# A change to a kernel

A Trainium2 kernel in Tile for eight cores. Each change is traced through the code before it is run; then its result is given, and at the end why.

## The inputs

From the reference program:

~~~python
kernel_name = 'mk_adj_preln_d2_adj_512_a450c2'
def setup_float32(seed: int = 0):
    np.random.seed(seed)
    _w = jnp.asarray
    def _rec_inputs():
        import jax
        import jax.numpy as jnp
        _gk = jax.random.key(0)
        x = -0.0002928 + 1 * jax.random.normal(jax.random.fold_in(_gk, 1), (128, 128, 512), jnp.float32)
        _a = jax.random.bernoulli(jax.random.fold_in(_gk, 2), 0.03125, (128, 128, 128))
        _a = jnp.logical_or(_a, jnp.swapaxes(_a, -1, -2))
        _a = jnp.logical_or(_a, jnp.eye(128, dtype=bool))
        _af = _a.astype(jnp.float32)
        _af = _af * jax.random.uniform(jax.random.fold_in(_gk, 3), (128, 128, 128), jnp.float32, 0.05, 1)
        adj = _af
        _nm = jnp.ones((128, 128), dtype=bool)
        nodemask = jnp.where(_nm, 1.0, 0.0).astype(jnp.float32)
        return x, adj, nodemask
    x, adj, nodemask = _rec_inputs()
    def _L0_gnn_setup():
        import jax, jax.numpy as jnp
        import numpy as np
        B, N, DIN, DOUT, K = (4, 2048, 512, 512, 3)
        key = jax.random.key(0)
        ks = jax.random.split(key, 8)
        X = jax.random.normal(ks[0], (B, N, DIN), dtype=jnp.float32)
        A = jax.random.uniform(ks[1], (B, N, N), dtype=jnp.float32)
        Wv = jax.random.normal(ks[2], (DIN, DOUT), dtype=jnp.float32) * 0.02
        bv = jax.random.normal(ks[3], (DOUT,), dtype=jnp.float32) * 0.02
        aw = jax.random.normal(ks[4], (2 * DOUT, 1), dtype=jnp.float32) * 0.05
        ab = jax.random.normal(ks[5], (1,), dtype=jnp.float32) * 0.05
        Wk = jax.random.normal(ks[6], (K, DIN, DOUT), dtype=jnp.float32) * 0.02
        bk = jax.random.normal(ks[7], (K, DOUT), dtype=jnp.float32) * 0.02
        return {'X': X, 'A': A, 'Wv': Wv, 'bv': bv, 'aw': aw, 'ab': ab, 'Wk': Wk, 'bk': bk}
    _L0_gnn_all = _L0_gnn_setup()
    _L0_gnn_in = {k: v for k, v in _L0_gnn_all.items() if k in ('Wv', 'bv', 'aw', 'ab', 'Wk', 'bk', )}
    del _L0_gnn_all
    def _L1_gnn_setup():
        import jax, jax.numpy as jnp
        import numpy as np
        B, N, IN_DIM, ATT_DIM = (2, 8192, 512, 512)
        key = jax.random.key(0)
        k1, k2, k3, k4 = jax.random.split(key, 4)
        X = jax.random.normal(k1, (B, N, IN_DIM), dtype=jnp.float32)
        adj = jax.random.uniform(k2, (B, N, N), dtype=jnp.float32)
        mask = jnp.ones((B, N), dtype=jnp.float32)
        Wqk = jax.random.normal(k3, (IN_DIM, 2 * ATT_DIM), dtype=jnp.float32) / np.sqrt(IN_DIM)
        Wv = jax.random.normal(k4, (IN_DIM, IN_DIM), dtype=jnp.float32) / np.sqrt(IN_DIM)
        return {'X': X, 'adj': adj, 'mask': mask, 'Wqk': Wqk, 'Wv': Wv}
    _L1_gnn_all = _L1_gnn_setup()
    _L1_gnn_in = {k: v for k, v in _L1_gnn_all.items() if k in ('Wqk', 'Wv', )}
    del _L1_gnn_all
    return {
        "x": x,
        "adj": adj,
        "nodemask": nodemask,
        "L0_gnn_Wv": _L0_gnn_in["Wv"],
        "L0_gnn_bv": _L0_gnn_in["bv"],
        "L0_gnn_aw": _L0_gnn_in["aw"],
        "L0_gnn_ab": _L0_gnn_in["ab"],
        "L0_gnn_Wk": _L0_gnn_in["Wk"],
        "L0_gnn_bk": _L0_gnn_in["bk"],
        "L1_gnn_Wqk": _L1_gnn_in["Wqk"],
        "L1_gnn_Wv": _L1_gnn_in["Wv"],
    }
def setup_inputs():
    return {k: jnp.asarray(v).astype(jnp.bfloat16) for k, v in setup_float32(0).items()}
~~~

## The kernel

This version passes the check below.

~~~python
from contextlib import ExitStack
from concourse import bass, mybir
from concourse.libnrt import ArmIdentity, PhysicalAddress, get_dma_mask_from_physical
from concourse.masks import make_identity
BF = mybir.dt.bfloat16
F32 = mybir.dt.float32
ALU = mybir.AluOpType
ACT = mybir.ActivationFunctionType
AX = mybir.AxisListType
ET = mybir.EngineType
NB = 16
D = 512
KC = D // 128
LN_EPS = 1e-5
INV_SCALE = 1.0 / (512.0 ** 0.5)
GN = 2
GROUPS = [(2 * i, 2) for i in range(7)] + [(14, 1), (15, 1)]
WAVES = [(2 * i, 2, 0, D) for i in range(5)] + [(10, 1, 0, D), (11, 1, 0, D)] + [
    (b, 1, h * D // 2, (h + 1) * D // 2) for b in range(12, 16) for h in range(2)]
DRAM_WAVES = 2
def input_shard_spec():
    c = ("core_a", "core_b", "hbm")
    return {
        "x": (c, None, None),
        "adj": (c, None, None),
        "nodemask": (c, None),
    }
def _phys_by_logical():
    phys = {}
    for k in range(512):
        a = ArmIdentity(k, n=512)
        phys[(a.node_id_4, a.logical)] = a.pa.phys
    return phys
class St:
    pass
def kernel(tc, ins, outs):
    nc = tc.nc
    x_d, adj_d, mask_d = ins["x"], ins["adj"], ins["nodemask"]
    out_d = outs[0]
    NG = len(GROUPS)
    with ExitStack() as es:
        def pool(name, bufs, **kw):
            return es.enter_context(tc.tile_pool(name=name, bufs=bufs, **kw))
        const = pool("const", 1)
        work = pool("work", 2)
        accp = pool("acc", 4, space=bass.MemoryType.PSUM)
        trp = pool("trp", 2, space=bass.MemoryType.PSUM)
        smp = pool("smp", 2, space=bass.MemoryType.PSUM)
        dpool = pool("dland", 1, space=bass.MemoryType.DRAM)
        recv = [const.tile([128, 7, n, c1 - c0_], BF, name=f"recv{i}") if i >= DRAM_WAVES else
                dpool.tile([7, n, 128, D], BF, name=f"recv{i}") for i, (s, n, c0_, c1) in enumerate(WAVES)]
        Mt = const.tile([128, KC, 8, 64], BF, name="Mt")
        cc = es.enter_context(tc.collective(
            replica_groups=[list(range(8))], shared_outs=[r[:] for r in recv] + [Mt[:]], sems=len(WAVES) + 1))
        xt = const.tile([128, NB, D], BF, name="xt")
        adj = const.tile([128, NB, 128], BF, name="adj")
        adjm = const.tile([128, NB, 128], BF, name="adjm")
        maskr = const.tile([GN, NG, 128], BF, name="maskr")
        wk = [const.tile([128, KC, D], BF, name=f"wk{i}") for i in range(3)]
        wv0 = const.tile([128, KC, D], BF, name="wv0")
        wq = const.tile([128, KC, D], BF, name="wq")
        wks = const.tile([64, D], BF, name="wks")
        wv1 = const.tile([128, KC, D], BF, name="wv1")
        rows = const.tile([12, 128], BF, name="rows")
        bk = const.tile([128, 3, D], BF, name="bk")
        abt = const.tile([128, 1], BF, name="abt")
        wview = lambda w: w.rearrange("(k p) c -> p k c", p=128)
        bview = lambda t, a, b: t[a:b, :, :].rearrange("b i d -> i b d")
        sp, aq = nc.sync, nc.scalar
        sp.dma_start(out=xt[:, 0, :], in_=x_d[0, :, :])
        aq.dma_start(out=rows[0:8, :], in_=ins["L0_gnn_aw"][:, :].rearrange("(r c) o -> r (c o)", c=128))
        sp.dma_start(out=xt[:, 1, :], in_=x_d[1, :, :])
        aq.dma_start(out=rows[8:12, :], in_=ins["L0_gnn_bv"][:].rearrange("(r c) -> r c", c=128))
        sp.dma_start(out=wv0[:], in_=wview(ins["L0_gnn_Wv"][:, :]))
        sp.dma_start(out=wk[2][:], in_=wview(ins["L0_gnn_Wk"][2, :, :]))
        aq.dma_start(out=abt[:], in_=ins["L0_gnn_ab"][:].partition_broadcast(128))
        sp.dma_start(out=xt[:, 2:4, :], in_=bview(x_d, 2, 4))
        sp.dma_start(out=wq[:], in_=wview(ins["L1_gnn_Wqk"][:, 0:D]))
        spid = nc.sync.partition_id()
        sp.dma_start(out=wks[:], in_=ins["L1_gnn_Wqk"][bass.ds(spid * 64, 64), D:2 * D])
        sp.dma_start(out=adj[:, 0:4, :], in_=bview(adj_d, 0, 4))
        sp.dma_start(out=wk[1][:], in_=wview(ins["L0_gnn_Wk"][1, :, :]))
        sp.dma_start(out=wk[0][:], in_=wview(ins["L0_gnn_Wk"][0, :, :]))
        sp.dma_start(out=xt[:, 4:6, :], in_=bview(x_d, 4, 6))
        sp.dma_start(out=bk[:], in_=ins["L0_gnn_bk"][:, :].partition_broadcast(128))
        sp.dma_start(out=adjm[:], in_=mask_d[:, :].partition_broadcast(128))
        sp.dma_start(out=adj[:, 4:, :], in_=bview(adj_d, 4, NB))
        sp.dma_start(out=wv1[:], in_=wview(ins["L1_gnn_Wv"][:, :]))
        sp.dma_start(out=xt[:, 6:10, :], in_=bview(x_d, 6, 10))
        sp.dma_start(out=xt[:, 10:NB, :], in_=bview(x_d, 10, NB))
        for g, (s, n) in enumerate(GROUPS):
            sp.dma_start(out=maskr[0:n, g, :], in_=mask_d[s:s + n, :])
        ident = const.tile([128, 128], BF, name="ident")
        make_identity(nc, ident[:])
        mhalf = const.tile([128, 4], F32, name="mhalf")
        nc.gpsimd.memset(mhalf[:], -0.5)
        identf = const.tile([128, 128], F32, name="identf")
        awbv = const.tile([128, 12], BF, name="awbv")
        u = const.tile([128, KC, 2], BF, name="u")
        c0 = const.tile([128, 2], F32, name="c0")
        bsum = const.tile([128, D], F32, name="bsum")
        bs = lambda b: slice(b * 128, (b + 1) * 128)
        def transpose_w(wt, dst, half, evac):
            transpose_ev(dst, half, evac, transpose_mm(wt, half))
        def transpose_mm(wt, half):
            p = accp.tile([128, 2, KC, 128], BF, name="acc")
            for ci in range(2):
                cch = half * 2 + ci
                for k in range(KC):
                    nc.tensor.transpose(p[:, ci, k, :], wt[:, k, cch * 128:(cch + 1) * 128], ident[:])
            return p
        def transpose_ev(dst, half, evac, p):
            evac(dst[:, half * 2:half * 2 + 2, :], p[:].rearrange("p a k c -> p a (k c)"))
        def prep_rows():
            pt = smp.tile([128, 1024], BF, name="sm")
            nc.tensor.transpose(pt[:, 0:12], rows[:, :], ident[0:12, 0:12])
            nc.vector.tensor_copy(awbv[:], pt[:, 0:12])
        def warm(n):
            p = accp.tile([128, D], F32, name="acc")
            for i in range(n):
                nc.tensor.matmul(p[:, 0:128], lhsT=ident[:], rhs=ident[:], start=True, stop=True)
        def prep_u2(wvT):
            bvb = work.tile([128, KC, 128], BF, name="bvb", bufs=1)
            nc.gpsimd.tensor_copy(bvb[:], awbv[:, 8:12].unsqueeze(2).to_broadcast([128, KC, 128]))
            awr = awbv[:, 0:8].rearrange("p (t k) -> p k t", t=2)
            pu = smp.tile([128, D], F32, name="sm")
            for k in range(KC):
                for c in range(KC):
                    nc.tensor.matmul(pu[:, 2 * k:2 * k + 2], lhsT=wvT[:, c, k * 128:(k + 1) * 128], rhs=awr[:, c, :],
                                     start=(c == 0), stop=(c == KC - 1))
            nc.vector.tensor_copy(u[:].rearrange("p k t -> p (k t)"), pu[:, 0:8])
            pc = smp.tile([128, D], F32, name="sm")
            for t in range(2):
                for c in range(KC):
                    nc.tensor.matmul(pc[:, 0:1], lhsT=bvb[:, c, :], rhs=awbv[:, t * 4 + c:t * 4 + c + 1],
                                     start=(t == 0 and c == 0), stop=(t == 1 and c == KC - 1))
            nc.vector.tensor_tensor(c0[:, 0:1], pc[:, 0:1], abt[:], ALU.add)
            nc.vector.tensor_scalar(c0[:, 1:2], c0[:, 0:1], 0.2, None, ALU.mult)
        def prep_wks():
            p = accp.tile([128, KC, 64], BF, name="acc")
            for k in range(KC):
                nc.tensor.transpose(p[:, k, :], wks[:, k * 128:(k + 1) * 128], ident[0:64, 0:64])
            wkT = work.tile([128, KC, 64], BF, name="wksT", bufs=1)
            nc.scalar.copy(wkT[:], p[:])
            return wkT
        def prep_M2(wqT, wkT):
            p = accp.tile([128, KC, 64], F32, name="acc")
            for k in range(KC):
                for a in range(KC):
                    nc.tensor.matmul(p[:, k, :], lhsT=wqT[:, a, k * 128:(k + 1) * 128], rhs=wkT[:, a, :],
                                     start=(a == 0), stop=(a == KC - 1))
            mine = work.tile([128, KC, 64], BF, name="mine", bufs=1)
            nc.scalar.copy(mine[:], p[:])
            sem = cc.sems[len(WAVES)]
            inc = cc.remote_dma_broadcast_einops(Mt[:], mine[:], remote_sem=sem, repeat="R p k c -> S p k R c")
            cc.wait_inc(sem, inc, acquire=[Mt[:]])
        G = [St() for _ in range(NG)]
        for g, (s, n) in enumerate(GROUPS):
            G[g].s, G[g].n = s, n
            G[g].x = [xt[:, s + b, :] for b in range(n)]
            G[g].x1, G[g].t, G[g].xb, G[g].y, G[g].z = [], [], [], [], []
        def st_a(q, b, xin, name):
            if b == 0:
                q.mv = work.tile([128, GN, 2], F32, name=name + "mv")
            q.st = work.tile([128, 6], F32, name=name + "st", bufs=4)
            nc.vector.bn_stats(q.st[:], xin)
        def st_b(q, b):
            nc.vector.bn_aggr(q.mv[:, b, :], q.st[:])
        def ln_stats(q, b, xin, name):
            st_a(q, b, xin, name)
            st_b(q, b)
        def ln_rstd(q, name):
            n = q.n
            q.rstd = work.tile([128, GN], F32, name=name + "rs")
            nc.vector.tensor_scalar(q.rstd[:, 0:n], q.mv[:, 0:n, 1], LN_EPS, None, ALU.add)
            nc.gpsimd.tensor_tensor(q.rstd[:, 0:n], q.rstd[:, 0:n], mhalf[:, 0:n], ALU.pow)
        def ln_norm(q, xin, name):
            hs = []
            for b in range(q.n):
                h = work.tile([128, D], BF, name=name + "h", bufs=4)
                nc.vector.tensor_scalar(h[:], xin[b], q.mv[:, b, 0:1], q.rstd[:, b:b + 1], ALU.subtract, ALU.mult)
                hs.append(h)
            return hs
        def tr(hs, name):
            hT = work.tile([128, KC, GN * 128], BF, name=name + "hT")
            for b in range(len(hs)):
                p = trp.tile([128, KC, 128], BF, name="tr")
                for k in range(KC):
                    nc.tensor.transpose(p[:, k, :], hs[b][:, k * 128:(k + 1) * 128], ident[:])
                nc.scalar.activation(hT[:, :, bs(b)], p[:], ACT.Relu)
            return hT
        def l0_ln1(g):
            q = G[g]
            for b in range(q.n):
                ln_stats(q, b, q.x[b], "a")
            ln_rstd(q, "a")
        def l0_ln2(g):
            G[g].h = ln_norm(G[g], G[g].x, "a")
        def l0_tr(g):
            q = G[g]
            q.hT = []
            for b in range(q.n):
                hT = work.tile([128, KC, 128], BF, name="ahT", bufs=4)
                p = trp.tile([128, KC, 128], BF, name="tr")
                for k in range(KC):
                    nc.tensor.transpose(p[:, k, :], q.h[b][:, k * 128:(k + 1) * 128], ident[:])
                nc.scalar.activation(hT[:], p[:], ACT.Relu)
                q.hT.append(hT)
        def l0_xb(g):
            q = G[g]
            for b in range(q.n):
                xb = work.tile([128, D], F32, name="xb", bufs=4)
                nc.gpsimd.tensor_tensor(xb[:], q.x[b], bsum[:], ALU.add)
                q.xb.append(xb)
        def l0_s(g):
            q = G[g]
            n = q.n
            ps = smp.tile([128, D], F32, name="sm")
            for b in range(n):
                for k in range(KC):
                    nc.tensor.matmul(ps[:, 2 * b:2 * b + 2], lhsT=q.hT[b][:, k, :], rhs=u[:, k, :],
                                     start=(k == 0), stop=(k == KC - 1))
            q.ps = ps
        def l0_s2(g):
            q = G[g]
            n = q.n
            pv = q.ps[:, 0:2 * n].rearrange("p (b t) -> p b t", t=2)
            q.sj = work.tile([128, GN], BF, name="sj")
            nc.vector.tensor_copy(q.sj[:, 0:n], pv[:, :, 0])
            q.si = work.tile([128, 2, GN], F32, name="si")
            nc.vector.tensor_scalar(q.si[:, 0, 0:n], pv[:, :, 1], c0[:, 0:1], None, ALU.add)
            nc.vector.tensor_scalar(q.si[:, 1, 0:n], q.si[:, 0, 0:n], 0.2, None, ALU.mult)
        def l0_pre(g):
            q = G[g]
            n = q.n
            pre = smp.tile([128, 4, 128], F32, name="sm")
            for b in range(n):
                nc.tensor.matmul(pre[:, b, :], lhsT=q.sj[:, b:b + 1].to_broadcast([128, 128]), rhs=ident[:],
                                 start=True, stop=True)
            q.ez = work.tile([128, GN, 128], BF, name="ez")
            q.ez2 = work.tile([128, GN, 128], BF, name="ez2")
            for b in range(n):
                nc.scalar.activation(q.ez[:, b, :], pre[:, b, :], ACT.Exp, bias=q.si[:, 0, b:b + 1])
                nc.scalar.activation(q.ez2[:, b, :], pre[:, b, :], ACT.Exp, bias=q.si[:, 1, b:b + 1], scale=0.2)
        def l0_Ta(g):
            q = G[g]
            nc.vector.tensor_tensor(q.ez[:, 0:q.n, :], q.ez[:, 0:q.n, :], q.ez2[:, 0:q.n, :], ALU.max)
        def l0_Tb(g):
            q = G[g]
            q.al = work.tile([128, GN, 128], BF, name="al")
            q.rs = work.tile([128, GN], F32, name="rs")
            for b in range(q.n):
                nc.vector.tensor_tensor_reduce(q.al[:, b, :], q.ez[:, b, :], adj[:, q.s + b, :], 1.0, 1e-12,
                                               ALU.mult, ALU.add, q.rs[:, b:b + 1])
        def l0_Tc(g):
            q = G[g]
            nc.vector.reciprocal(q.rs[:, 0:q.n], q.rs[:, 0:q.n])
        def l0_Td(g, b):
            q = G[g]
            if b == 0:
                q.T = work.tile([128, GN, 128], BF, name="T")
            if b < q.n:
                nc.vector.tensor_scalar(q.T[:, b, :], q.al[:, b, :], q.rs[:, b:b + 1], None, ALU.mult)
        def l0_T(g):
            l0_Ta(g)
            l0_Tb(g)
            l0_Tc(g)
            l0_Td(g, 0)
            l0_Td(g, 1)
        def l0_TT(g):
            q = G[g]
            ptt = trp.tile([128, KC, 128], BF, name="tr")
            for b in range(q.n):
                nc.tensor.transpose(ptt[:, b, :], q.T[:, b, :], ident[:])
            q.TT = work.tile([128, GN, 128], BF, name="TT")
            nc.scalar.copy(q.TT[:, 0:q.n, :], ptt[:, 0:q.n, :])
        def l0_Y(g, b):
            q = G[g]
            p = accp.tile([128, D], F32, name="acc")
            for k in range(KC):
                nc.tensor.matmul(p[:], lhsT=q.hT[b][:, k, :], rhs=wk[2][:, k, :], start=(k == 0), stop=(k == KC - 1))
            y = work.tile([128, D], BF, name="y", bufs=4)
            nc.scalar.copy(y[:], p[:])
            q.y.append(y)
        def l0_Z(g, b):
            p = accp.tile([128, D], F32, name="acc")
            l0_Zk(g, b, p)
            l0_Zt(g, b, p)
        def l0_Zk(g, b, p, k0=0, k1=KC):
            q = G[g]
            for k in range(k0, k1):
                nc.tensor.matmul(p[:], lhsT=q.hT[b][:, k, :], rhs=wk[1][:, k, :], start=(k == 0), stop=False)
        def l0_Zt(g, b, p):
            q = G[g]
            nc.tensor.matmul(p[:], lhsT=q.TT[:, b, :], rhs=q.y[b][:], start=False, stop=True)
            z = work.tile([128, D], BF, name="z", bufs=4)
            nc.scalar.copy(z[:], p[:])
            q.z.append(z)
        def l0_H(g, b):
            q = G[g]
            p = accp.tile([128, D], F32, name="acc")
            for k in range(KC):
                nc.tensor.matmul(p[:], lhsT=q.hT[b][:, k, :], rhs=wk[0][:, k, :], start=(k == 0), stop=False)
            nc.tensor.matmul(p[:], lhsT=q.TT[:, b, :], rhs=q.z[b][:], start=False, stop=True)
            q.hp = p
        def l0_t(g, b):
            q = G[g]
            p = q.hp
            t = work.tile([128, D], BF, name="t", bufs=3)
            nc.vector.tensor_tensor(t[:], p[:], q.xb[b][:], ALU.add)
            q.t.append(t)
        def l0_x1a(g, b):
            q = G[g]
            x1 = work.tile([128, D], BF, name="x1", bufs=6)
            nc.vector.tensor_tensor(x1[:], q.t[b][:], q.x[b], ALU.max)
            q.x1.append(x1)
        def l0_x1b(g, b):
            st_a(G[g], b, G[g].x1[b][:], "b")
        def l0_x1c(g, b):
            st_b(G[g], b)
        def l0_x1d(g):
            ln_rstd(G[g], "b")
        def l0_x1(g, b):
            l0_x1a(g, b)
            l0_x1b(g, b)
            l0_x1c(g, b)
            if b == G[g].n - 1:
                l0_x1d(g)
        def l1_norm(g):
            G[g].h2 = ln_norm(G[g], [t[:] for t in G[g].x1], "b")
        def l1_tr(g):
            G[g].h2T = tr(G[g].h2, "b")
        def l1_G(g, half):
            q = G[g]
            w = q.n * 128
            if half == 0:
                q.GT = work.tile([128, KC, GN * 128], BF, name="GT")
            p = accp.tile([128, 2, w], F32, name="acc")
            e0 = half * 2
            for e in range(2):
                for k in range(KC):
                    nc.tensor.matmul(p[:, e, :], lhsT=Mt[:, k, 2 * (e0 + e):2 * (e0 + e) + 2, :].rearrange("p r c -> p (r c)"),
                                     rhs=q.h2T[:, k, 0:w], start=(k == 0), stop=(k == KC - 1))
            nc.scalar.copy(q.GT[:, e0:e0 + 2, 0:w], p[:])
        def l1_S(g):
            q = G[g]
            n = q.n
            pS = smp.tile([128, 4, 128], F32, name="sm")
            for b in range(n):
                for e in range(KC):
                    nc.tensor.matmul(pS[:, b, :], lhsT=q.GT[:, e, bs(b)], rhs=q.h2T[:, e, bs(b)],
                                     start=(e == 0), stop=(e == KC - 1))
            sm = work.tile([128, GN, 128], BF, name="sm_")
            q.w = work.tile([128, GN], F32, name="w")
            for b in range(n):
                nc.vector.tensor_tensor_reduce(sm[:, b, :], pS[:, b, :], adjm[:, q.s + b, :], 1.0, 0.0,
                                               ALU.mult, ALU.add, q.w[:, b:b + 1])
        def l1_pw(g):
            q = G[g]
            n = q.n
            pw = smp.tile([128, D], F32, name="sm")
            nc.tensor.transpose(pw[0:n, 0:128], q.w[:, 0:n], identf[:])
            nw = work.tile([GN, 128], F32, name="nw")
            mx = work.tile([GN, 4], F32, name="mx")
            nc.vector.tensor_tensor_reduce(nw[0:n, :], pw[0:n, 0:128], maskr[0:n, g, :], INV_SCALE, -3.0e38,
                                           ALU.mult, ALU.max, mx[0:n, 2:3])
            nc.vector.tensor_scalar(mx[0:n, 0:1], mx[0:n, 2:3], -1.0, None, ALU.mult)
            er = work.tile([GN, 128], F32, name="er")
            nc.scalar.activation(er[0:n, :], nw[0:n, :], ACT.Exp, bias=mx[0:n, 0:1], accum_out=mx[0:n, 1:2])
            q.er, q.mx = er, mx
        def l1_sf(g):
            q = G[g]
            n = q.n
            nc.vector.reciprocal(q.mx[0:n, 3:4], q.mx[0:n, 1:2])
            if n == 1:
                q.dg = q.mx[0:1, 3:4]
            else:
                dg = work.tile([GN, GN], F32, name="dg")
                nc.vector.tensor_scalar(dg[:], identf[0:n, 0:n], q.mx[0:n, 3:4], None, ALU.mult)
                q.dg = dg[:]
        def l1_pp(g):
            q = G[g]
            n = q.n
            pp = smp.tile([128, D], F32, name="sm")
            nc.tensor.matmul(pp[:, 0:n], lhsT=q.er[0:n, :], rhs=q.dg, start=True, stop=True)
            q.p = pp
        def l1_vk(g, b, p, k0, k1):
            q = G[g]
            for k in range(k0, k1):
                nc.tensor.matmul(p[:], lhsT=q.h2T[:, k, bs(b)], rhs=wv1[:, k, :], start=(k == 0), stop=(k == KC - 1))
        def l1_v(g, b):
            p = accp.tile([128, D], F32, name="acc")
            l1_vk(g, b, p, 0, KC)
            return p
        def l1_out(g, b, p, ca=0, cb=D):
            q = G[g]
            nc.vector.scalar_tensor_tensor(q.x[b][:, ca:cb], p[:, ca:cb], q.p[:, b:b + 1], q.x1[b][:, ca:cb],
                                           ALU.mult, ALU.add)
        def sends(lo, hi, ca=0, cb=D):
            for wv, (s0, n, a, b) in enumerate(WAVES):
                if lo < s0 + n <= hi and ca < b <= cb:
                    send(wv)
        phys_of = _phys_by_logical()
        out_v = out_d[:, :, :].rearrange("(r b) i d -> i r b d", r=8)
        out_f = out_d[:, :, :].rearrange("(r b) i d -> r (b i d)", r=8)
        def send(wv):
            s0, n, ca, cb = WAVES[wv]
            sem = cc.sems[wv]
            sv = xt[:, s0:s0 + n, ca:cb]
            for arm in tc.SwitchCoreId([ET.Pool, ET.SP]):
                rank = arm.logical % 8
                if rank == 0:
                    inc = 0
                    for r in range(1, 8):
                        inc += bin(get_dma_mask_from_physical(phys_of[(arm.node_id_4, arm.logical + r)], arm.pa.phys)).count("1")
                    nc.sync.dma_start(out=out_v[:, 0, s0:s0 + n, ca:cb], in_=sv)
                    cc.wait_inc(sem, inc, acquire=[recv[wv][:]])
                    if wv < DRAM_WAVES:
                        nc.sync.dma_start(out=out_f[1:8, s0 * 128 * D:(s0 + n) * 128 * D],
                                          in_=recv[wv][:].rearrange("r b i d -> r (b i d)"))
                    else:
                        for b in range(n):
                            nc.sync.dma_start(out=out_v[:, 1:8, s0 + b, ca:cb], in_=recv[wv][:, :, b, :])
                else:
                    tgt = phys_of[(arm.node_id_4, arm.logical - rank)]
                    pa = PhysicalAddress.from_phys(tgt, node_id=arm.node_id_4)
                    dst = (recv[wv][rank - 1, :, :, :].rearrange("b i d -> i b d") if wv < DRAM_WAVES
                           else recv[wv][:, rank - 1, :, :])
                    cc.remote_dma(dst, sv, remote_sem=sem, pid=pa.pnc, routing_id=pa.rid,
                                  dma_engine_mask=get_dma_mask_from_physical(arm.pa.phys, tgt))
        def prep_pool():
            nc.gpsimd.tensor_tensor(bsum[:], bk[:, 0, :], bk[:, 1, :], ALU.add)
            nc.gpsimd.tensor_tensor(bsum[:], bsum[:], bk[:, 2, :], ALU.add)
        def prep_adjm(g):
            q = G[g]
            sl = slice(q.s, q.s + q.n)
            nc.gpsimd.tensor_tensor(adjm[:, sl, :], adj[:, sl, :], adjm[:, sl, :], ALU.mult)
        with tc.manual_schedule(engines={ET.PE, ET.DVE, ET.Activation, ET.Pool}):
            def each(f, gs, *a):
                for g in gs:
                    f(g, *a)
            def step(g, p, nxs, y=True, late=False):
                if y:
                    l0_Y(g, 0)
                    l0_Y(g, 1)
                    l0_TT(g)
                each(l0_ln1, nxs)
                l0_Z(g, 0)
                l1_tr(p)
                l0_Z(g, 1)
                each(l0_ln2, nxs)
                l1_G(p, 0)
                l1_G(p, 1)
                each(l0_tr, nxs)
                l1_S(p)
                l0_H(g, 0)
                l1_pw(p)
                l0_t(g, 0)
                for nx in nxs:
                    l0_s(nx)
                    l0_s2(nx)
                l0_x1a(g, 0)
                l0_H(g, 1)
                l0_x1b(g, 0)
                each(l0_pre, nxs)
                l1_sf(p)
                l0_x1c(g, 0)
                l0_t(g, 1)
                ts = [] if late else nxs
                each(l0_Ta, ts)
                l0_x1a(g, 1)
                each(l0_Tb, ts)
                l0_x1b(g, 1)
                each(l0_Tc, ts)
                l0_x1c(g, 1)
                each(l0_Td, ts, 0)
                l0_x1d(g)
                each(l0_Td, ts, 1)
                v0 = l1_v(p, 0)
                v1 = l1_v(p, 1)
                l1_pp(p)
                l1_out(p, 0, v0)
                l1_norm(g)
                l1_out(p, 1, v1)
                if not late:
                    for nx in nxs:
                        l0_xb(nx)
                        prep_adjm(nx)
                    sends(G[p].s, G[p].s + 2)
                    return
                for i, nx in enumerate(nxs):
                    l0_T(nx)
                    l0_xb(nx)
                    prep_adjm(nx)
                    sends(G[p].s + i, G[p].s + i + 1)
            warm(28)
            l0_ln1(0)
            l0_ln2(0)
            prep_rows()
            nc.gpsimd.tensor_copy(identf[:], ident[:])
            wvT = work.tile([128, KC, D], BF, name="wT", bufs=1)
            transpose_w(wv0, wvT, 0, nc.vector.tensor_copy)
            l0_tr(0)
            transpose_w(wv0, wvT, 1, nc.vector.tensor_copy)
            l0_Y(0, 0)
            ln_stats(G[1], 0, G[1].x[0], "a")
            prep_u2(wvT)
            ln_stats(G[1], 1, G[1].x[1], "a")
            ln_rstd(G[1], "a")
            l0_Y(0, 1)
            l0_s(0)
            l0_s2(0)
            l0_ln2(1)
            wqT = work.tile([128, KC, D], BF, name="wT", bufs=1)
            wq0 = transpose_mm(wq, 0)
            l0_pre(0)
            transpose_w(wq, wqT, 1, nc.vector.tensor_copy)
            l0_tr(1)
            transpose_ev(wqT, 0, nc.scalar.copy, wq0)
            wkT = prep_wks()
            l0_T(0)
            l0_ln1(2)
            l0_Y(1, 0)
            prep_M2(wqT, wkT)
            l0_s(1)
            l0_s2(1)
            l0_ln2(2)
            l0_TT(0)
            l0_Y(1, 1)
            l0_pre(1)
            prep_pool()
            l0_xb(0)
            l0_Z(0, 0)
            l0_T(1)
            l0_Z(0, 1)
            l0_TT(1)
            l0_H(0, 0)
            l0_t(0, 0)
            l0_x1(0, 0)
            l0_H(0, 1)
            l0_t(0, 1)
            l0_x1(0, 1)
            l0_Z(1, 0)
            l1_norm(0)
            l0_xb(1)
            prep_adjm(0)
            prep_adjm(1)
            l0_tr(2)
            l0_Z(1, 1)
            l0_s(2)
            l0_s2(2)
            l0_H(1, 0)
            l0_t(1, 0)
            l0_x1(1, 0)
            l1_tr(0)
            l0_pre(2)
            l0_H(1, 1)
            l0_t(1, 1)
            l0_x1(1, 1)
            l0_T(2)
            l1_norm(1)
            l1_G(0, 0)
            l1_G(0, 1)
            l0_Y(2, 0)
            l1_S(0)
            l0_TT(2)
            l0_Y(2, 1)
            l1_pw(0)
            l1_sf(0)
            v0 = l1_v(0, 0)
            l0_xb(2)
            prep_adjm(2)
            v1 = l1_v(0, 1)
            l1_pp(0)
            l1_out(0, 0, v0)
            l1_out(0, 1, v1)
            sends(0, 2)
            step(2, 1, [3], y=False)
            step(3, 2, [4])
            step(4, 3, [5])
            step(5, 4, [6])
            step(6, 5, [7, 8], late=True)
            A, B, p = 7, 8, 6
            l0_Y(A, 0)
            l0_Y(B, 0)
            l1_tr(p)
            za = accp.tile([128, D], F32, name="acc")
            l0_Zk(A, 0, za)
            l1_G(p, 0)
            l0_TT(A)
            l1_G(p, 1)
            l0_TT(B)
            l0_Zt(A, 0, za)
            zb = accp.tile([128, D], F32, name="acc")
            l0_Zk(B, 0, zb, 0, 2)
            l1_S(p)
            l0_H(A, 0)
            l1_pw(p)
            l0_t(A, 0)
            l0_Zk(B, 0, zb, 2, KC)
            l0_Zt(B, 0, zb)
            l0_x1a(A, 0)
            l1_sf(p)
            l0_x1b(A, 0)
            l0_x1c(A, 0)
            l0_x1d(A)
            v0 = l1_v(p, 0)
            l1_pp(p)
            l1_out(p, 0, v0, 0, D // 2)
            l1_out(p, 0, v0, D // 2, D)
            sends(12, 13, 0, D // 2)
            sends(12, 13, D // 2, D)
            l1_norm(A)
            l0_H(B, 0)
            l0_t(B, 0)
            l1_tr(A)
            l0_x1(B, 0)
            v1 = l1_v(p, 1)
            l1_out(p, 1, v1, 0, D // 2)
            l1_out(p, 1, v1, D // 2, D)
            sends(13, 14, 0, D // 2)
            sends(13, 14, D // 2, D)
            l1_norm(B)
            l1_G(A, 0)
            l1_G(A, 1)
            va = accp.tile([128, D], F32, name="acc")
            l1_vk(A, 0, va, 0, 2)
            l1_S(A)
            l1_tr(B)
            l1_vk(A, 0, va, 2, 4)
            l1_pw(A)
            l1_sf(A)
            l1_G(B, 0)
            l1_G(B, 1)
            vb = accp.tile([128, D], F32, name="acc")
            l1_vk(B, 0, vb, 0, 1)
            l1_pp(A)
            l1_vk(B, 0, vb, 1, 2)
            l1_out(A, 0, va, 0, D // 2)
            sends(14, 15, 0, D // 2)
            l1_S(B)
            l1_out(A, 0, va, D // 2, D)
            sends(14, 15, D // 2, D)
            l1_vk(B, 0, vb, 2, 4)
            l1_pw(B)
            l1_sf(B)
            l1_pp(B)
            l1_out(B, 0, vb, 0, D // 2)
            sends(15, 16, 0, D // 2)
            l1_out(B, 0, vb, D // 2, D)
            sends(15, 16, D // 2, D)
~~~

## The check

Each version is built for the chip and then run in the instruction-level simulator with its race detector on. The run must end, and the outputs must be finite and agree with the reference within bounds. A version can fail by a data race, a semaphore race, a deadlock, NaN or inf, wrong values, a read of memory that it has not written, or a refusal by the build. The simulator fills memory that was never written with NaN and refuses most reads of bytes that still belong to an earlier tile. Tile gives a tile its slot at its first write; tiles of one tag take their slots in the order in which the code first writes them, while other ready work may be reordered; a deadlock over slots is found when the kernel is built. The race detector takes semaphore waits and drains, with what follows from them, as order. Queue order serves between TensorE's matmuls and transposes, except in the row-tile case below; on another engine it does not order a compute instruction's write after an earlier compute instruction's read, whatever the distance. It also counts as data races, when nothing orders them, two engines on one PSUM bank and 32-partition quadrant, reads included; two matmuls from different row tiles of one tiling mode into one bank and quadrant; and two Pool instructions in which different Q7 cores both read or both write the same 16 partitions, the cores being counted from each operand's start partition. A wait on an engine's compute instruction covers its earlier compute instructions. Most reads of SBUF or PSUM bytes last written under another tensor's name are refused, padding included.

## Change 1, to the kernel above

~~~diff
--- before.py
+++ after.py
@@ -272,8 +272,10 @@
             ptt = trp.tile([128, KC, 128], BF, name="tr")
             for b in range(q.n):
                 nc.tensor.transpose(ptt[:, b, :], q.T[:, b, :], ident[:])
+            if q.n == 1:
+                nc.tensor.transpose(ptt[:, 1, :], adjm[:, q.s, :], ident[:])
             q.TT = work.tile([128, GN, 128], BF, name="TT")
-            nc.scalar.copy(q.TT[:, 0:q.n, :], ptt[:, 0:q.n, :])
+            nc.scalar.copy(q.TT[:], ptt[:, 0:GN, :])
         def l0_Y(g, b):
             q = G[g]
             p = accp.tile([128, D], F32, name="acc")
@@ -384,6 +386,43 @@
             pp = smp.tile([128, D], F32, name="sm")
             nc.tensor.matmul(pp[:, 0:n], lhsT=q.er[0:n, :], rhs=q.dg, start=True, stop=True)
             q.p = pp
+        def u_norm(g):
+            q = G[g]
+            h = work.tile([128, D], BF, name="bh", bufs=4)
+            nc.vector.tensor_scalar(h[:], q.x1[0][:], q.mv[:, 0, 0:1], 0.0, ALU.subtract, ALU.max)
+            q.h2 = [h]
+        def u_r(g):
+            q = G[g]
+            pr = trp.tile([128, 256], F32, name="tr")
+            nc.tensor.transpose(pr[0:1, 0:128], q.rstd[:, 0:1], identf[:])
+            q.rr = work.tile([1, 2, 128], F32, name="rr")
+            nc.vector.tensor_copy(q.rr[:, 0, :], pr[0:1, 0:128])
+            nc.vector.tensor_tensor(q.rr[:, 1, :], pr[0:1, 0:128], maskr[0:1, g, :], ALU.mult)
+        def u_S(g):
+            q = G[g]
+            pS = smp.tile([128, 4, 128], F32, name="sm")
+            for e in range(KC):
+                nc.tensor.matmul(pS[:, 0, :], lhsT=q.h2T[:, e, 0:128], rhs=q.GT[:, e, 0:128],
+                                 start=(e == 0), stop=(e == KC - 1))
+            q.sa = work.tile([128, 128], F32, name="sa")
+            nc.vector.tensor_tensor(q.sa[:], pS[:, 0, :], q.TT[:, 1, :], ALU.mult)
+        def u_pw(g):
+            q = G[g]
+            pw = smp.tile([128, D], F32, name="sm")
+            nc.tensor.matmul(pw[0:1, 0:128], lhsT=q.rstd[:, 0:1], rhs=q.sa[:], start=True, stop=True)
+            nw = work.tile([GN, 128], F32, name="nw")
+            mx = work.tile([GN, 4], F32, name="mx")
+            nc.vector.tensor_tensor_reduce(nw[0:1, :], pw[0:1, 0:128], q.rr[:, 1, :], INV_SCALE, -3.0e38,
+                                           ALU.mult, ALU.max, mx[0:1, 2:3])
+            nc.vector.tensor_scalar(mx[0:1, 0:1], mx[0:1, 2:3], -1.0, None, ALU.mult)
+            er = work.tile([GN, 128], F32, name="er")
+            nc.scalar.activation(er[0:1, :], nw[0:1, :], ACT.Exp, bias=mx[0:1, 0:1], accum_out=mx[0:1, 1:2])
+            q.er, q.mx = er, mx
+        def u_sf(g):
+            q = G[g]
+            nc.vector.reciprocal(q.mx[0:1, 3:4], q.mx[0:1, 1:2])
+            nc.vector.tensor_tensor(q.er[0:1, :], q.er[0:1, :], q.rr[:, 0, :], ALU.mult)
+            q.dg = q.mx[0:1, 3:4]
         def l1_vk(g, b, p, k0, k1):
             q = G[g]
             for k in range(k0, k1):
@@ -603,6 +642,7 @@
             l1_sf(p)
             l0_x1b(A, 0)
             l0_x1c(A, 0)
+            u_norm(A)
             l0_x1d(A)
             v0 = l1_v(p, 0)
             l1_pp(p)
@@ -610,40 +650,44 @@
             l1_out(p, 0, v0, D // 2, D)
             sends(12, 13, 0, D // 2)
             sends(12, 13, D // 2, D)
-            l1_norm(A)
             l0_H(B, 0)
             l0_t(B, 0)
             l1_tr(A)
-            l0_x1(B, 0)
+            l0_x1a(B, 0)
+            l0_x1b(B, 0)
+            l0_x1c(B, 0)
+            u_norm(B)
+            l0_x1d(B)
             v1 = l1_v(p, 1)
             l1_out(p, 1, v1, 0, D // 2)
             l1_out(p, 1, v1, D // 2, D)
             sends(13, 14, 0, D // 2)
             sends(13, 14, D // 2, D)
-            l1_norm(B)
             l1_G(A, 0)
             l1_G(A, 1)
             va = accp.tile([128, D], F32, name="acc")
             l1_vk(A, 0, va, 0, 2)
-            l1_S(A)
+            u_S(A)
+            u_r(A)
             l1_tr(B)
             l1_vk(A, 0, va, 2, 4)
-            l1_pw(A)
-            l1_sf(A)
+            u_pw(A)
+            u_sf(A)
             l1_G(B, 0)
             l1_G(B, 1)
             vb = accp.tile([128, D], F32, name="acc")
             l1_vk(B, 0, vb, 0, 1)
             l1_pp(A)
+            u_r(B)
             l1_vk(B, 0, vb, 1, 2)
             l1_out(A, 0, va, 0, D // 2)
             sends(14, 15, 0, D // 2)
-            l1_S(B)
+            u_S(B)
             l1_out(A, 0, va, D // 2, D)
             sends(14, 15, D // 2, D)
             l1_vk(B, 0, vb, 2, 4)
-            l1_pw(B)
-            l1_sf(B)
+            u_pw(B)
+            u_sf(B)
             l1_pp(B)
             l1_out(B, 0, vb, 0, D // 2)
             sends(15, 16, 0, D // 2)
~~~

### Trace

1. Hunks in order.
 - `l0_TT`: for `q.n == 1`, one extra PE transpose of `adjm[:, q.s, :]` into `ptt[:, 1, :]` (tag `tr`); the Activation copy now moves all of `TT`.
 - New functions `u_norm` (tag `bh`), `u_r` (PSUM tag `tr`, new SBUF tag `rr`), `u_S` (PSUM tag `sm`, new SBUF tag `sa`), `u_pw` (`sm`, `nw`, `mx`, `er`) and `u_sf`.
 - Tail: `u_norm(A)` goes ahead of `l0_x1d(A)`, and `l1_norm(A)` goes. `l0_x1(B, 0)` is spelled out with `u_norm(B)` inside, and `l1_norm(B)` goes.
 - Tail: `l1_S`, `l1_pw`, `l1_sf` become `u_S`, `u_pw`, `u_sf` for groups 7 and 8, with `u_r(A)` before `l1_tr(B)` and `u_r(B)` after `l1_pp(A)`.

2. `l0_TT`. Who writes `adjm[:, 14, :]` and `adjm[:, 15, :]` before PE reads them? The DMA fills `adjm`, then `prep_adjm(7)` and `prep_adjm(8)` run on Pool in the late loop of `step(6, 5, [7, 8], late=True)`. `prep_adjm(8)` is queued behind `sends(10, 11)`. That send needs `l1_out(5, 0, v0)`, which comes earlier on DVE, so PE waiting at `l0_TT(8)` makes no cycle. The transpose is bf16 into a bf16 tile. With n = 2 both columns are written by the loop, with n = 1 by the loop and the new line, so the widened copy reads no unwritten bytes.

3. Algebra. `u_norm` computes h' = max(x1 − mean, 0). Since rstd r > 0, the old h equals r·h'. `u_S` swaps the operands, so partition j, column i holds S[i,j]/(r_i r_j). `q.TT[:, 1, :]` is adjm transposed, [j, i]. In `u_pw`, `lhsT=q.rstd[:, 0:1]` sums over j with weight r_j and leaves w_i/r_i. `q.rr[:, 1, :]` holds r_i·mask_i and restores the logit. The Exp accumulates its sum before `u_sf` multiplies `er` by r_i, so the denominator is unscaled, and r_i makes up for v' = v/r_i. The second Relu in `tr` changes nothing. Values agree.

4. `u_norm` operands: one per-partition F32 scalar and one immediate, SBUF to SBUF. `mv` is written by `l0_x1c`, which precedes it in both places. Tag `bh` gets one tile for A and one for B, as many as before.

5. `rstd` lifetime. `q.rstd` is now read by PE in `u_r` and `u_pw`. `ln_rstd(q, "b")` gives it tag `brs` with two slots, and A and B are the last two tiles of that tag, so nothing takes the slots away. Only column 0 is written, and only column 0 is read. The Pool `pow` is a tracked producer for the PE reads.

6. Tag `tr`, two slots. The late order is tr(6) twice, TT(7), TT(8), tr(A), pr(A), tr(B), pr(B). pr(B) can take pr(A)'s slot. Could the DVE reads of pr(A) sit behind something waiting on pr(B)? DVE runs `u_S(A)`, `u_r(A)`, `u_pw(A)`, `u_sf(A)`, then `u_r(B)`, so pr(A) is released first. The tile is 256 × 4 = 1024 bytes, equal to the old `tr`, and stays in one bank. The F32 transpose uses F32 `identf`, like types.

7. Tag `sm`, two slots: pp(6), S(A), pw(A), pp(A), S(B), pw(B), pp(B). pw(A) can take the slot of pp(6), released by `l1_out(p, 1, ...)`, earlier on DVE. pw(B) can take the slot of S(B), whose last read in `u_S(B)` DVE runs before the reduce of `u_pw(B)`. No cycle.

8. Engines. `u_pw` contracts over 128 partitions in F32 and writes `pw[0:1, 0:128]`. Each DVE instruction has at most one PSUM tensor input: `pr` with `maskr`, `pS` with `TT`, `pw` with `rr`, all starting at partition 0. No new Pool instruction appears, and the new banks are handed from PE to DVE with tracked waits.

9. Space. New SBUF tags in `work` with two slots: `rr` 2·128·4 = 1024 bytes, twice 2048; `sa` 512 bytes, twice 1024. Growth is 3072 bytes per partition; the one-partition `rr` still reserves its bytes in all partitions. Is the room there? The `const` pool:
 - `recv` in SBUF: 3·14336 + 2·7168 + 8·3584 = 86016.
 - Mt 4096, xt 16384, adj and adjm 8192, maskr 2304, wk 12288, wv0, wq and wv1 12288: 55552, running 141568.
 - wks 1024, rows 256, bk 3072, ident 256, identf 512, bsum 2048: 7168, running 148736.
 - abt, mhalf, awbv, u, c0 padded to 32 bytes each: 160. Total 148896.

10. The `work` pool before the change:
 - bvb 1024, wT 4096, wksT 512, mine 512: 6144.
 - ah, bh, ahT, bhT: 4·4096 = 16384; xb 8192.
 - y and z 8192, t 3072, x1 6144, GT 4096: 21504.
 - ez, ez2, al, T, TT, sm_, nw, er: 8·1024 = 8192.
 - Small tags padded to 32 bytes: amv, bmv, ars, brs, rs, sj, si, w, mx, dg at 64 each, 640; ast and bst at 128 each, 256: 896.
 The sum is 61312. With `const` that is 210208 bytes before the change and 213280 after.

11. The limit. The Trainium skill's SBUF page gives 224 KiB active less 16 KiB of descriptor scratch, about 208 KiB, which is 212992 bytes. The old kernel leaves 2784 bytes; the new one needs 3072 and is 288 over. The total hangs on the 32-byte padding: unpadded, the small tiles shrink by 582 bytes and the kernel would fit by 294. The padding of SBUF tiles to 32 bytes in each partition is a stated rule of the allocator, so the padded sum counts. `sm_`, `wT` and `bvb` keep their slots because their tags are still used.

12. Weighing. Values, slot order, deadlock and operand legality all close. The one open fault is space: two new double-buffered tags push the padded total 288 bytes past 208 KiB, which the build would meet before any run. The margin is thin and the limit is given as approximate, so a pass stays possible. If it fits, the riskiest new access is the PE read of `adjm[:, q.s, :]`, covered by `prep_adjm(nx)`. The forecast is a refusal by the build for lack of SBUF.

Verdict before the run: the build refuses it (chance of passing: 38 in 100).

### Result

The version was refused by the build.

~~~text
ValueError: Not enough space for pool "work" with 62.875 kb per partition, max_allocated=0 in MemoryType.SB. There was 62.4375 kb per partition left
Pool allocated at kernel.py:55
~~~

## Trying a fix

Steps 9 to 12 found it. Pool "work" asks 62.875 kb, 64384 bytes, exactly step 10's 61312 plus 3072; 62.4375 kb, 63936 bytes, was left. A repair must save 448 bytes. One slot for `rr` saves 1024: its A tile is finished before DVE reaches `u_r(B)`.

~~~diff
--- before.py
+++ after.py
@@ -396,5 +396,5 @@
             pr = trp.tile([128, 256], F32, name="tr")
             nc.tensor.transpose(pr[0:1, 0:128], q.rstd[:, 0:1], identf[:])
-            q.rr = work.tile([1, 2, 128], F32, name="rr")
+            q.rr = work.tile([1, 2, 128], F32, name="rr", bufs=1)
             nc.vector.tensor_copy(q.rr[:, 0, :], pr[0:1, 0:128])
             nc.vector.tensor_tensor(q.rr[:, 1, :], pr[0:1, 0:128], maskr[0:1, g, :], ALU.mult)
~~~

The pool falls to 63360 bytes against 63936, so it fits with 576 spare. The single slot makes the first write of `u_r(B)` wait for the last read in `u_sf(A)`, which stands earlier on DVE and waits for nothing behind `u_r(B)`, so no cycle arises. The risk left is a second fault that the space error hid, in the new F32 matmul, the `adjm` transpose or the mixed scalars of `u_norm`; none shows in the code. Chance of passing: 85 in 100.

The patched version passed the check.

The run confirms that one slot for `rr` makes `work` fit and that the wait it adds closes no cycle; the patched version was not run on a chip. The patch cures the fault for the check and keeps the whole change. It gives up the second slot, so `u_r(B)` may not write before `u_sf(A)` has read. One slot for `sa` would save 512 bytes, also more than the 448 needed; no run shown tried it.

## Why change 1 failed

The deciding rule is that every tag's tile size, padded to 32 bytes, times its slots, summed, must fit the space left for its pool. The sizes come from the code and the limit from the message. Before the change `work` stayed 2624 bytes under that limit, which is what protected these lines. Tags in a pool opened as `pool("work", 2)` take two slots unless `bufs` says otherwise, and one-partition tiles reserve their bytes in every partition.

On a chip. The build refuses this version, so no program exists and nothing reaches a chip.

The trace in hindsight. The forecast was right. Steps 9 to 11 decided it, and the padded sum of step 10 plus the growth of step 9 holds.

Step 11 is false in "leaves 2784 bytes" and "288 over": the space left is 63936, so the figures are 2624 and 448; step 12 repeats the 288. Its 212992 − 148896 = 64096 is 160 bytes above the message; the printed lines do not show where those 160 bytes go. For the same reason "would fit by 294" is wrong: taking 582 off a total that is 448 over leaves 134 to spare.

The result settles the doubt about padding, since the padded `work` sum is the message's figure. The trace named no second fault, and the patched version passed without one showing.

To carry over. When a change adds tags to a double-buffered pool of a nearly full SBUF, add up every tag padded to 32 bytes and times its `bufs`, counting a one-partition tile in full. Take a slack of a few hundred bytes under an approximate limit as undecided.
